# A change to a kernel

A Trainium2 kernel in raw Bass. Each change is traced through the code before it is run; then its result is given, and at the end why.

## The inputs

From the reference program:

~~~python
kernel_name = 'mk_adj_seq_d2_adj_r2_1f9991'
~~~

The reference program's inputs, by name, type and shape:

~~~text
x: float32 [16, 512, 256]
adj: int32 [16, 512, 512]
L0_gnn_Wq: float32 [2, 128, 256]
L0_gnn_bq: float32 [2, 128]
L0_gnn_Wk: float32 [2, 128, 256]
L0_gnn_bk: float32 [2, 128]
L0_gnn_Wc: float32 [2, 256, 256]
L0_gnn_ln_g: float32 [2, 256]
L0_gnn_ln_b: float32 [2, 256]
L1_gnn_Wq: float32 [256, 256]
L1_gnn_bq: float32 [256]
L1_gnn_Wk: float32 [256, 256]
L1_gnn_bk: float32 [256]
L1_gnn_Wv: float32 [256, 256]
L1_gnn_bv: float32 [256]
L1_gnn_Wo: float32 [256, 256]
L1_gnn_bo: float32 [256]
L1_gnn_gamma: float32 [256]
L1_gnn_beta: float32 [256]
~~~

## The kernel

This version passes the check below. Parts that the changes do not touch are left out, as marked.

~~~python
from contextlib import ExitStack
import concourse.bass as bass
from concourse import mybir
P = 128
NB, N, D = 16, 512, 256
F = 128
H, HD = 8, 32
NT = N // P
DC = D // P
LN_EPS = 1e-5
L0_SCALE = float(F) ** -0.5
L1_SCALE = float(HD) ** -0.5
MASKED = -1e30
ALL_MASKED = 1e28
BIG = 3e38
LOOP_SLOTS = [("H", 2, "i"), ("L", 1, "i+1"), ("H", 3, "i"), ("H", 4, "i"), ("H", 5, "i"), ("L", 0, "i+2"),
              ("H", 6, "i"), ("H", 7, "i"), ("H", 0, "i+1"), ("H", 1, "i+1")]
LOOPS = NB - 2
TAIL_SLOTS = ([("H", 2, "i"), ("L", 1, "i+1")] + [("H", h, "i") for h in range(3, 8)]
              + [("H", h, "i+1") for h in range(8)])
AHEAD = 3
LOOP_JOBS = [
    ("V", 1, "i", 0, (0, 1)),
    ("X", 0, "i+2", 0, (0, 2)),
    ("M", None, "i+2", 0, (3,)),
    ("QK", 1, "i+2", 0, (4, 5)),
    ("AV", 1, "i+1", 1, (6, 7, 8, 9)),
    ("OG", 1, "i", 0, (11, 13, 16)),
    ("N", None, "i+1", 1, (11,)),
    ("M", None, "i+2", 1, (11,)),
    ("R", None, "i", 0, (13,)),
    ("X2", 0, "i+1", 0, (14, 15)),
    ("XW", 0, "i+2", 0, (16, 18)),
    ("QH", 0, "i+1", 0, (20, 21)),
    ("AV", 0, "i+2", 0, (22, 24, 24, 25)),
    ("QH", 0, "i+1", 1, (26, 28)),
    ("N", None, "i+2", 0, (27,)),
    ("X", 1, "i+2", 1, (29, 29)),
    ("R", None, "i", 1, (31,)),
    ("OG", 0, "i", 1, (31, 33, 34)),
    ("QK", 1, "i+2", 1, (32, 32)),
    ("XW", 1, "i+2", 1, (35, 39)),
    ("WO", 0, "i", 0, (37, 37)),
]
PRO_BLOCKS = [
    ([("L", 0, 0)], [("X", 0, 0, 0), ("S", 1, 0, 0), ("QK", 0, 0, 0)],
     [("XW", 1, 0, 0, (0, 0)), ("W", None, 0, 1, (1,)), ("AV", 0, 0, 0, (2, 3, 3, 3)), ("N", None, 0, 0, (3,))]),
    ([("L", 1, 0)], [("X", 1, 0, 1), ("QK", 0, 0, 1)],
     [("M", None, 1, 0, (0,)), ("XW", 1, 0, 1, (0, 0)), ("W", None, 0, 2, (1,)), ("AV", 0, 0, 1, (2, 3, 3, 3)), ("X", 1, 1, 0, (3, 3)), ("N", None, 0, 1, (3,)), ("M", None, 1, 1, (3,)),
      ("X2", 0, 0, 0, (3, 3)), ("QK", 1, 1, 0, (3, 3)), ("QH", 0, 0, 0, (3, 3)), ("XW", 1, 1, 0, (3, 3)),
      ("QH", 0, 0, 1, (3, 3))]),
    ([("L", 0, 1), ("H", 0, 0), ("H", 1, 0)], [],
     [("AV", 1, 1, 0, (2, 3, 4, 4)), ("N", None, 1, 0, (5,)),
      ("X", 1, 1, 1, (7, 7)), ("QK", 0, 1, 1, (9, 9)), ("XW", 1, 1, 1, (10, 11))]),
]
TAIL_JOBS = [
    ("V", 0, "i", 0, (0, 0)),
    ("AV", 1, "i+1", 1, (6, 8, 8, 9)),
    ("R", None, "i", 0, (10,)),
    ("N", None, "i+1", 1, (11,)),
    ("OG", 1, "i", 0, (11, 12, 14)),
    ("X2", 0, "i+1", 0, (13, 13)),
    ("QH", 0, "i+1", 0, (15, 16)),
    ("QH", 1, "i+1", 1, (18, 19)),
    ("OG", 1, "i", 1, (26, 28, 29)),
    ("R", None, "i", 1, (26,)),
    ("V", 0, "i+1", 0, (30, 31)),
    ("WO", 0, "i", 0, (33, 35)),
    ("R", None, "i+1", 0, (42,)),
    ("OG", 0, "i+1", 0, (43, 45, 48)),
    ("R", None, "i+1", 1, (59,)),
    ("OG", 0, "i+1", 1, (59, 59, 59)),
    ("WO", 1, "i+1", 0, (59, 59)),
]
PARTS = {"AV": 4, "OG": 3, "R": 1, "N": 1, "S": 1, "W": 1, "M": 1}
DVE_TILES, LAST_DVE_TILES = (3,), (1, 3)
def graph_attention(nc, x, adj, l0, l1, out):
    fp32, fp16, bf16, i32 = mybir.dt.float32, mybir.dt.float16, mybir.dt.bfloat16, mybir.dt.int32
    ALU, ACT = mybir.AluOpType, mybir.ActivationFunctionType
# ... lines 80 to 83 left out
    with ctx:
        def sb(name, shape, dt=fp32):
            return ctx.enter_context(nc.sbuf_tensor(name, shape, dt))
        def sem(name):
            return ctx.enter_context(nc.semaphore(name))
# ... lines 89 to 94 left out
        wo1 = sb("wo1", [P, DC, D])
        bq0 = sb("bq0", [P, 2])
        bk0 = sb("bk0", [P, 2])
        bq1 = sb("bq1", [P, DC])
        bk1 = sb("bk1", [P, DC])
        gain_c = sb("gain_c", [P, 2, DC])
        shift_c = sb("shift_c", [P, 2, DC])
        bx1 = sb("bx1", [P, D], fp16)
        mean_64 = sb("mean_64", [P, P], fp16)
        bv1 = sb("bv1", [P, D])
        gain = sb("gain", [P, 3, D])
        shift = sb("shift", [P, 3, D])
# ... lines 107 to 117 left out
        kt0 = sb("kt0", [P, 2, N], fp16)
        xw = sb("xw", [P, 2, NT, D], fp16)
        pt_l = sb("pt_l", [P, 2, NT, N], fp16)
        y_l = sb("y_l", [P, NT, D])
        xt2 = sb("xt2", [P, 2, DC, N], fp16)
        parts = sb("parts", [P, DC, 4, N], fp16)
        stack = sb("stack", [P, H, 2, N], fp16)
        v1 = sb("v1", [P, NT, D])
        pt_h = sb("pt_h", [P, 4, NT, N])
        rb = sb("rb", [P, N])
# ... lines 128 to 138 left out
        r_h = sb("r_h", [P, 4, NT])
        r_wide = ot[:, 1].rearrange("p (t h d) -> p t h d", t=NT, h=4)
        stats = {s: sb(f"stats_{s}", [P, NT, 6]) for s in "LF"}
        moments = {s: sb(f"moments_{s}", [P, NT, 2]) for s in "LF"}
        minus_mean = {s: sb(f"minus_mean_{s}", [P, NT]) for s in "LF"}
        var_eps = {s: sb(f"var_eps_{s}", [P, NT]) for s in "LF"}
        rstd = {s: sb(f"rstd_{s}", [P, NT]) for s in "LF"}
        shift_wide = rb[:].rearrange("p (l c n) -> p l c n", l=2, c=DC)
        bo1 = ot[:, 1, 0:D]
        adj_spare = mask_h[:].rearrange("p t n -> p (t n)").bitcast(i32).rearrange("p (t n) -> p t n", t=2)
        raw_flat = pt_h[:].rearrange("p h t n -> p (h t n)")
        raw, at = {}, 0
        for name, width in (("wq0", 2 * DC * F), ("wk0", 2 * DC * F), ("wc0", 2 * DC * D),
                            ("wq1", DC * D), ("wk1", DC * D), ("wv1", DC * D)):
            raw[name] = raw_flat[:, at:at + width]
            at += width
        ps_s = [ctx.enter_context(nc.psum_tensor(f"ps_s{n}", [P, N], fp32)) for n in range(2)]
        ps_t = [ctx.enter_context(nc.psum_tensor(f"ps_t{n}", [P, NT, P], fp32)) for n in range(2)]
        ps_j = [[ctx.enter_context(nc.psum_tensor(f"ps_j{a}{h}", [P, N], fp32)) for h in range(2)]
                for a in range(2)]
        bounce = nc.dram_tensor("bounce", [DC, 4, HD, 4, N], fp16).ap()
        weights_in = sem("weights_in")
        ident_zero, ident_in, half_in = sem("ident_zero"), sem("ident_in"), sem("half_in")
        mean_in, bo_added, bx1_hi = sem("mean_in"), sem("bo_added"), sem("bx1_hi")
        pt_lo_ready, xw_hi = sem("pt_lo_ready"), sem("xw_hi")
        x_in, adj_in = sem("x_in"), sem("adj_in")
        mask0_ready, mask1_ready = sem("mask0_ready"), sem("mask1_ready")
        maskh_ready = [sem(f"maskh{r}_ready") for r in range(NT)]
        scores_done, masked, exps = sem("scores_done"), sem("masked"), sem("exps")
        transposed, copied_act, copied_dve = sem("transposed"), sem("copied_act"), sem("copied_dve")
        done = {j: sem(f"{j}_done") for j in
                ("X", "QK", "AV", "XW", "X2", "Q", "K", "V", "O", "RB", "WO")}
        xt_hi, qk_hi, xt2_hi = sem("xt_hi"), sem("qk_hi"), sem("xt2_hi")
        xt_ready, qk_ready, xw_ready = sem("xt_ready"), sem("qk_ready"), sem("xw_ready")
        xt2_ready, v_ready = sem("xt2_ready"), sem("v_ready")
        weights0_in, biases_in, wide_ready = sem("weights0_in"), sem("biases_in"), sem("wide_ready")
        bias_sums, bias_ready = sem("bias_sums"), sem("bias_ready")
        scaled, weights_hi, weights_ready = sem("scaled"), sem("weights_hi"), sem("weights_ready")
        hi_ready = {j: sem(f"{j}_hi_ready") for j in "QK"}
        lo_ready = {j: sem(f"{j}_lo_ready") for j in "QK"}
        bounced = [sem(f"bounced{c}") for c in range(DC)]
        stacked = [sem(f"stacked{c}") for c in range(DC)]
        rinv_ready, r_l_ready = sem("rinv_ready"), sem("r_l_ready")
        sum_f_ready, r_h_ready, r_wide_ready = sem("sum_f_ready"), sem("r_h_ready"), sem("r_wide_ready")
        rb_ready, ot_ready = sem("rb_ready"), sem("ot_ready")
        y_ready = {s: sem(f"y_ready_{s}") for s in "LF"}
        stats_ready = {s: sem(f"stats_ready_{s}") for s in "LF"}
        aggregated = {s: sem(f"aggregated_{s}") for s in "LF"}
        moments_ready = {s: sem(f"moments_ready_{s}") for s in "LF"}
        rstd_ready = {s: sem(f"rstd_ready_{s}") for s in "LF"}
        normed = {s: sem(f"normed_{s}") for s in "LF"}
        gained = {s: sem(f"gained_{s}") for s in "LF"}
        ln_done = {s: sem(f"ln_done_{s}") for s in "LF"}
        xres_ready, out_stored = sem("xres_ready"), sem("out_stored")
        last_rows, last_stored = sem("last_rows"), sem("last_stored")
        waits_passed = sem("waits_passed")
        FIRST = 2
        N_WEIGHTS0_IN = 2 + 3 + 3
        N_BIASES_IN = 5
        N_WEIGHTS_IN = 2 + 2 * 3
        def slots_before(i):
            return sum(len(slots) for slots, _, _ in PRO_BLOCKS) + len(LOOP_SLOTS) * i
        LAST_SLOTS = slots_before(LOOPS) + len(TAIL_SLOTS) - H
        def by_dve(q, r):
            return r in (LAST_DVE_TILES if isinstance(q, int) and q >= LAST_SLOTS else DVE_TILES)
        def copied(q, r):
            mine = [t for t in range(NT) if by_dve(q, t) == by_dve(q, r)]
            before = q * (len(DVE_TILES) if by_dve(q, r) else NT - len(DVE_TILES))
            if isinstance(q, int) and q >= LAST_SLOTS:
                more = (q - LAST_SLOTS) * (len(LAST_DVE_TILES) - len(DVE_TILES))
                before += more if by_dve(q, r) else -more
            return copied_dve if by_dve(q, r) else copied_act, before + mine.index(r) + 1
        def early(count, n):
            return isinstance(count, int) and count < n
        def settle(eng):
            eng.sem_inc(waits_passed, 1)
        def program(walk, loop):
            q, last = 0, []
            for n, (slots, pre, jobs) in enumerate(PRO_BLOCKS):
                after = ("H", 2, 0) if n == len(PRO_BLOCKS) - 1 else None
                walk(block(q, slots, pre=pre, jobs=jobs, last=last, after=after))
                q += len(slots)
                last += [row[:4] for row in (*pre, *jobs)]
            def named(rows, i):
                graph_of = {"i": i, "i+1": i + 1, "i+2": i + 2}
                return [tuple(graph_of.get(v, v) if isinstance(v, str) else v for v in row) for row in rows]
            def before_loop_body(i):
                return [("WO", 0, i - 1, 0), ("XW", 1, i + 1, 1)]
# ... lines 227 to 232 left out
        class block:
            def __init__(self, q0, slots, pre=(), jobs=(), last=(), before=False, after=None):
                self.q0, self.slots, self.before, self.after = q0, slots, before, after
                self.n = len(slots) * NT
                in_bank = {pair: (name, b, l) for name, pair, b, l in last if pair is not None}
                self.pre, self.jobs = [], {}
                for name, pair, b, l in pre:
# ... lines 240 to 246 left out
            def tile(self, k):
                s, r = k // NT, k % NT
                if s < len(self.slots):
                    return (self.q0 + s, r, *self.slots[s])
                return None if self.after is None else (self.q0 + s, r, *self.after)
            def tiles_at(self, k, ahead):
                first = not self.before and k == 0
                ks = range(0 if first else k + ahead, k + ahead + 1)
                return [t for t in map(self.tile, ks) if t is not None]
            def slot_of(self, kind, n, b):
                for s, (kind_, n_, b_) in enumerate(self.slots):
                    same_graph = b is b_ or (isinstance(b, int) and isinstance(b_, int) and b == b_)
                    if (kind_, n_) == (kind, n) and same_graph:
                        return self.q0 + s
                return self.q0 - 1
            def late_jobs(self, k):
                got = list(self.jobs.get(k - 1, ()))
                return got + (list(self.jobs.get(k, ())) if k >= self.n - 1 else [])
        PART_PAIRS = ((0, 0), (0, 1), (1, 0))
# ... lines 266 to 277 left out
        def _(sp):
            def load_adj(b, h):
                if not early(b, 1):
                    sp.wait_ge(mask0_ready, 2 * b + h)
                    settle(sp)
                dst = adj_spare if early(b, 1) and h == 1 else adj_t[:]
                sp.dma_start(dst, adj_v[b][:, 2 * h:2 * h + 2]).then_inc(adj_in, 16)
# ... lines 285 to 291 left out
            for name, src in (("wq1", l1["Wq"]), ("wk1", l1["Wk"]), ("wv1", l1["Wv"])):
                sp.dma_start(raw[name].rearrange("p (c e) -> p c e", c=DC),
                             src.rearrange("(c p) e -> p c e", p=P)).then_inc(weights0_in, 16)
            for dst, src in ((bq0, l0["bq"]), (bk0, l0["bk"]), (bq1, l1["bq"]), (bk1, l1["bk"])):
                sp.dma_start(dst[:], src).then_inc(biases_in, 16)
            load_adj(0, 0)
            load_adj(0, 1)
            sp.dma_start(bv1[:], l1["bv"].partition_broadcast(P)).then_inc(biases_in, 16)
            sp.dma_start(wo1[:], l1["Wo"].rearrange("(c p) e -> p c e", p=P)).then_inc(weights_in, 16)
            sp.dma_start(bo1, l1["bo"].partition_broadcast(P)).then_inc(weights_in, 16)
# ... lines 302 to 304 left out
            def load_x(b):
                sp.wait_ge(y_ready["L"], 2 * (2 * (b - 1) + 1))
                settle(sp)
                sp.dma_start(x0[:], x_v[b]).then_inc(x_in, 16)
            def copy_mask1(b):
                if not early(b, 1):
                    for r in range(NT):
                        sp.wait_ge(maskh_ready[r], 16 * b)
                        settle(sp)
                sp.wait_ge(mask0_ready, 2 * (b + 1))
                settle(sp)
                sp.dma_start(mask_a1[:], mask_a0[:]).then_inc(mask1_ready, 16)
            def copy_maskh(b, tiles, each):
                for r in range(NT):
                    sp.wait_ge(masked, tiles + each * (r + 1))
                    settle(sp)
                    sp.wait_ge(mask1_ready, 16 * (b + 1))
                    settle(sp)
                    sp.dma_start(mask_h[:, r], mask_a1[:, r]).then_inc(maskh_ready[r], 16)
            def stack_parts(c, b, tiles):
# ... lines 325 to 335 left out
                for s in range(4):
                    qa, ka = s // 2, 2 + s % 2
                    for dst, a in ((0, qa), (1, ka)):
                        sp.dma_start(stack[HD * s:HD * s + HD, 4 * c:4 * c + 4, dst, :],
                                     bounce[c, :, :, a, :].rearrange("g d n -> d g n")).then_inc(stacked[c], 16)
            load_adj(1, 0)
# ... lines 342 to 366 left out
        def _(pool):
# ... lines 368 to 373 left out
            def rstd_of(s, c):
                pool.wait_ge(moments_ready[s], c + 1)
                pool.tensor_tensor(rstd[s][:], var_eps[s][:], minus_half[:], ALU.pow).then_inc(rstd_ready[s], 1)
            def gain_and_shift(s, c, y, norm, dst):
                g = gain[:, norm:norm + 1, :].to_broadcast([P, NT, D])
                h = shift[:, norm:norm + 1, :].to_broadcast([P, NT, D])
                pool.tensor_tensor(dst[:], y[:], g, ALU.mult).then_inc(gained[s], 1)
                pool.wait_ge(gained[s], c + 1)
                pool.tensor_tensor(dst[:], dst[:], h, ALU.add).then_inc(ln_done[s], 1)
            def layer_norm_l0(b, l, dst):
                rstd_of("L", 2 * b + l)
                pool.wait_ge(normed["L"], 2 * b + l + 1)
                gain_and_shift("L", 2 * b + l, y_l, l, dst)
            def residual(b):
                pool.wait_ge(ln_done["L"], 2 * b + 2)
                settle(pool)
                pool.tensor_copy(y_f[:], x2[:]).then_inc(xres_ready, 1)
            def finish(b):
# ... lines 392 to 394 left out
                for t in range(NT):
                    last = pool.tensor_scalar(y_f[:, t], y_f[:, t], minus_mean["F"][:, t:t + 1],
                                              rstd["F"][:, t:t + 1], ALU.add, ALU.mult)
                last.then_inc(normed["F"], 1)
                pool.wait_ge(normed["F"], b + 1)
# ... lines 400 to 403 left out
            pool.wait_ge(weights_in, 16 * N_WEIGHTS_IN)
            pool.tensor_tensor(shift[:, 1], shift[:, 1], bo1, ALU.add).then_inc(bo_added, 1)
            pool.wait_ge(bo_added, 1)
            layer_norm_l0(0, 0, x1)
# ... lines 408 to 420 left out
        def _(pe):
            def bank(pair, half, before):
                name, b, l = before or (None, None, None)
                if name == "S":
                    pe.wait_ge(bias_ready, 1)
                if name == "X":
                    pe.wait_ge(xt_ready, 2 * (2 * b + l) + half + 1)
                if name == "QK":
                    pe.wait_ge(qk_ready, 2 * (2 * b + l) + half + 1)
                if name == "XW":
                    pe.wait_ge(xw_ready, 2 * (2 * b + l) + half + 1)
                if name == "AV":
                    pe.wait_ge(y_ready["L"], 2 * (2 * b + l) + half + 1)
# ... lines 434 to 460 left out
            def split_product(dst, lhs, rhs, chunks=DC, more=False):
                terms = [(a, c, e) for e in range(chunks) for a, c in PART_PAIRS]
                for n, (a, c, e) in enumerate(terms):
                    last = pe.matmul(dst, lhs(a, e), rhs(c, e), start=n == 0,
                                     stop=n == len(terms) - 1 and not more)
                return last
            def transposes(q, r, kind, n, b, before_last):
                pe.wait_ge(exps, NT * q + r + 1)
                if before_last is not None and before_last[2] == "L":
                    q_, r_, _, l, b_ = before_last
                    pe.wait_ge(pt_lo_ready, NT * (2 * b_ + l) + r_ + 1)
                if not early(NT * q + r, 2):
                    pe.wait_ge(*(copied(q, r - 2) if r >= 2 else copied(q - 1, r + 2)))
                for t in range(NT):
                    last = pe.transpose(ps_t[r % 2][:, t], probs[:, r, t * P:(t + 1) * P], ident[:])
                last.then_inc(transposed, 1)
            def job(name, pair, b, l, half, before, blk_):
                L = 2 * b + l
                if name == "S":
                    def shift_through(n, w, c0, shift_n):
                        for c in range(DC):
                            last = pe.matmul(ps_j[pair][1][:, n:n + 1], w(c)[:, c0:c0 + P],
                                             shift_c[:, shift_n, c:c + 1], start=c == 0, stop=c == DC - 1)
                        return last
                    bank(pair, 0, before)
                    bank(pair, 1, before)
                    pe.wait_ge(weights0_in, 16 * N_WEIGHTS0_IN)
                    pe.wait_ge(wide_ready, 1)
# ... lines 489 to 498 left out
                if name == "X":
# ... lines 500 to 503 left out
                    src = y_l if l else x0
                    out_bank = bank(pair, half, before)
                    for t in range(NT):
                        last = pe.transpose(out_bank[:, t * P:(t + 1) * P], src[:, t, half * P:(half + 1) * P], ident[:])
                    last.then_inc(done["X"], 1)
                if name == "X2":
                    if early(b, 1) and half == 0:
                        pe.wait_ge(weights_in, 16 * N_WEIGHTS_IN)
                    pe.wait_ge(normed["L"], 2 * b + 2)
                    out_bank = bank(pair, half, before)
                    for t in range(NT):
                        last = pe.transpose(out_bank[:, t * P:(t + 1) * P], y_l[:, t, half * P:(half + 1) * P], ident[:])
                    last.then_inc(done["X2"], 1)
                if name == "QK":
                    pe.wait_ge(xt_ready, 2 * L + 2)
                    if early(L, 2) and half == 0:
                        pe.wait_ge(weights_ready, L + 1)
                    out_bank = bank(pair, half, before)
                    w = (wq0, wk0)[half]
                    last = split_product(out_bank[:], lambda a, c: w[:, a, l, c], lambda a, c: xt[:, a, c])
                    last.then_inc(done["QK"], 1)
                if name == "AV":
                    r = half
                    pe.wait_ge(pt_lo_ready, NT * L + r + 1)
                    if r == 0:
                        pe.wait_ge(xw_ready, 2 * L + 2)
                    out_bank = bank(pair, r // 2, before if r % 2 == 0 else None)
                    at = (r % 2) * D
                    last = split_product(out_bank[:, at:at + D], lambda a, t: pt_l[:, a, t, r * P:(r + 1) * P],
                                         lambda a, t: xw[:, a, t], NT)
                    last.then_inc(done["AV"], 1)
                if name == "XW":
                    pe.wait_ge(xt_ready, 2 * L + 2)
                    out_bank = bank(pair, half, before)
                    for t in range(2):
                        at = (2 * half + t) * P
                        last = split_product(out_bank[:, t * D:(t + 1) * D], lambda a, c: xt[:, a, c, at:at + P],
                                             lambda a, c: wc0[:, a, l, c], more=l == 1)
                        if l == 1:
                            last = pe.matmul(out_bank[:, t * D:(t + 1) * D], mean_64[:], bx1[:],
                                             start=False, stop=True)
                    last.then_inc(done["XW"], 1)
                if name == "QH":
                    pe.wait_ge(xt2_ready, 2 * b + 2)
                    if early(b, 1) and half == 0:
                        pe.wait_ge(weights_ready, 3)
                    out_bank = bank(pair, half, before)
                    w = (wq1, wk1)[half]
                    last = split_product(out_bank[:], lambda a, c: w[:, a, c, l * P:(l + 1) * P],
                                         lambda a, c: xt2[:, a, c])
                    last.then_inc(done["QK"[half]], 1)
                if name == "V":
                    pe.wait_ge(xt2_ready, 2 * b + 2)
                    out_bank = bank(pair, half, before)
                    for t in range(2):
                        at = (2 * half + t) * P
# ... lines 560 to 562 left out
                if name == "OG":
                    g, r = l, half
                    if r < 2:
                        for tile in range(2 * r, 2 * r + 2):
                            pe.wait_ge(*copied(blk_.slot_of("H", 4 * g + 3, b), tile))
                        if r == 0:
                            pe.wait_ge(v_ready, 2 * b + 2)
                        out_bank = bank(pair, 0, before if r == 0 else None)
                        for t in range(NT):
                            for h in range(4):
                                col = (4 * g + h) * HD
                                last = pe.matmul(out_bank[h * HD:(h + 1) * HD, 2 * r * P:2 * (r + 1) * P],
                                                 v1[:, t, col:col + HD], pt_h[:, h, t, 2 * r * P:2 * (r + 1) * P],
                                                 start=t == 0, stop=t == NT - 1)
                        last.then_inc(done["O"], 1)
                    else:
                        pe.wait_ge(r_wide_ready, 2 * b + g + 1)
                        out_bank = bank(pair, 1, before)
                        for t in range(NT):
                            last = pe.transpose(out_bank[:, t * P:(t + 1) * P],
                                                r_wide[:, t].rearrange("p h d -> p (h d)"), ident[:])
                        last.then_inc(done["RB"], 1)
                if name == "WO":
                    pe.wait_ge(ot_ready, FIRST + 2 * b + 2)
                    out_bank = bank(pair, half, before)
                    for t in range(2):
                        at = (2 * half + t) * P
# ... lines 590 to 593 left out
            def walk(b_):
                for j in b_.pre:
                    job(*j, b_)
                for k in range(b_.n):
                    ahead = b_.tiles_at(k, AHEAD)
                    if k == 0 and not b_.before:
                        for t in ahead:
                            scores(*t)
                        ahead = []
                    transposes(*b_.tile(k), b_.tile(k - 2) if k >= 2 else None)
                    for t in ahead:
                        scores(*t)
                    for j in b_.jobs.get(k, ()):
                        job(*j, b_)
            pe.sem_inc(done["RB"], FIRST)
            pe.wait_ge(ident_in, 1)
            pe.wait_ge(mean_in, 1)
            program(walk, pe.Fori)
        @blk.scalar
        def _(act):
            def exp(q, r, kind, n, b):
                tile = NT * q + r
                act.wait_ge(masked, tile + 1)
                if not early(tile, 4):
                    act.wait_ge(transposed, tile - 3)
                nm, total = (nm_l, sum_l) if kind == "L" else (nm_h, sum_h)
                act.activation(probs[:, r], masked_s[:, r], ACT.Exp, bias=nm[:, n, r:r + 1], scale=-1.0,
                               accum_out=total[:, n, r:r + 1]).then_inc(exps, 1)
            def copy_tile(q, r, kind, n, b):
                act.wait_ge(transposed, NT * q + r + 1)
                dst = (pt_l[:, 0] if kind == "L" else pt_h[:, n % 4])[:, :, r * P:(r + 1) * P]
                act.activation(dst, ps_t[r % 2][:], ACT.Copy).then_inc(copied_act, 1)
            def job(name, pair, b, l, half, before, blk_):
                L = 2 * b + l
                if name == "S":
                    act.wait_ge(weights0_in, 16 * N_WEIGHTS0_IN)
                    for full, part in split_weights[0]:
                        act.activation(part(0), full, ACT.Copy).then_inc(weights_hi, 1)
                    act.wait_ge(biases_in, 16 * N_BIASES_IN)
                if name == "W":
                    act.wait_ge(scaled, l)
                    for full, part in split_weights[l]:
                        act.activation(part(0), full, ACT.Copy).then_inc(weights_hi, 1)
                if pair is None:
                    return
                bank = ps_j[pair][half % 2][:]
                if name == "X":
                    act.wait_ge(done["X"], 2 * L + half + 1)
                    act.activation(xt[:, 0, half], bank, ACT.Copy).then_inc(xt_hi, 1)
                if name == "X2":
                    act.wait_ge(done["X2"], 2 * b + half + 1)
                    act.activation(xt2[:, 0, half], bank, ACT.Copy).then_inc(xt2_hi, 1)
                if name == "QK":
                    act.wait_ge(done["QK"], 2 * L + half + 1)
                    dst, bias = ((qt0, bq0), (kt0, bk0))[half]
                    act.activation(dst[:, 0], bank, ACT.Identity, bias=bias[:, l:l + 1]).then_inc(qk_hi, 1)
                if name == "XW":
                    act.wait_ge(done["XW"], 2 * L + half + 1)
                    act.activation(xw[:, 0, 2 * half:2 * half + 2].rearrange("p t e -> p (t e)"), bank, ACT.Copy)\
                        .then_inc(xw_hi, 1)
                if name == "QH":
                    act.wait_ge(done["QK"[half]], DC * b + l + 1)
                    if not early(b, 1):
                        act.wait_ge(bounced[l], 16 * b)
                    bias = (bq1, bk1)[half]
                    act.activation(parts[:, l, 2 * half], bank, ACT.Identity, bias=bias[:, l:l + 1])\
                        .then_inc(hi_ready["QK"[half]], 1)
                if name == "OG" and half == 2:
                    g = l
                    act.wait_ge(done["RB"], FIRST + 2 * b + g + 1)
                    act.wait_ge(ot_ready, FIRST + 2 * b + g)
                    act.activation(rb[:], ps_j[pair][1][:], ACT.Copy).then_inc(rb_ready, 1)
            def walk(b_):
                for j in b_.pre:
                    job(*j, b_)
                for k in range(b_.n):
                    for t in b_.tiles_at(k, 1):
                        exp(*t)
                    copy_now(b_, k)
                    for j in b_.late_jobs(k):
                        job(*j, b_)
            def copy_now(b_, k):
                t = b_.tile(k)
                if not by_dve(*t[:2]):
                    copy_tile(*t)
            act.sem_inc(rb_ready, FIRST)
            program(walk, act.Fori)
        @blk.vector
        def _(dve):
            def mask(q, r, kind, n, b):
                tile = NT * q + r
                dve.wait_ge(scores_done, tile + 1)
                if not early(tile, 4):
                    dve.wait_ge(exps, tile - 3)
                if kind == "L":
                    if r == 0:
                        dve.wait_ge(*((mask1_ready, 16 * (b + 1)) if n else (mask0_ready, 2 * (b + 1))))
                    m, nm, scale = (mask_a0, mask_a1)[n], nm_l, L0_SCALE
                else:
                    if n == 0:
                        dve.wait_ge(maskh_ready[r], 16 * (b + 1))
                    m, nm, scale = mask_h, nm_h, L1_SCALE
                settle(dve)
                dve.tensor_tensor_reduce(out=masked_s[:, r], in0=ps_s[r % 2][:], in1=m[:, r], scale=-scale,
                                         scalar=BIG, op0=ALU.add, op1=ALU.min,
                                         accum_out=nm[:, n, r:r + 1]).then_inc(masked, 1)
            def copy_tile(q, r, kind, n, b):
                dve.wait_ge(transposed, NT * q + r + 1)
                dst = (pt_l[:, 0] if kind == "L" else pt_h[:, n % 4])[:, :, r * P:(r + 1) * P]
                dve.tensor_copy(dst, ps_t[r % 2][:]).then_inc(copied_dve, 1)
            def low_tile(q, r, kind, n, b):
                dve.wait_ge(transposed, NT * q + r + 1)
                dve.wait_ge(*copied(q, r))
                at = slice(r * P, (r + 1) * P)
                low_part(pt_l[:, 1, :, at], ps_t[r % 2][:], pt_l[:, 0, :, at], pt_lo_ready)
            def statistics(s, c, y, half):
                dve.wait_ge(y_ready[s], (FIRST if s == "F" else 0) + 2 * c + half + 1)
                for t in range(2 * half, 2 * half + 2):
                    last = dve.bn_stats(stats[s][:, t], y[:, t])
                last.then_inc(stats_ready[s], 1)
                if half == 1:
                    dve.wait_ge(stats_ready[s], 2 * c + 2)
                    settle(dve)
                    for t in range(NT):
                        last = dve.bn_aggr(moments[s][:, t], stats[s][:, t])
                    last.then_inc(aggregated[s], 1)
                    dve.wait_ge(aggregated[s], c + 1)
                    dve.tensor_scalar(minus_mean[s][:], moments[s][:, :, 0], -1.0, None, ALU.mult)
                    dve.tensor_scalar(var_eps[s][:], moments[s][:, :, 1], LN_EPS, None, ALU.add)\
                        .then_inc(moments_ready[s], 1)
            def low_part(dst, full, high, ready):
                dve.tensor_tensor(dst, full, high, ALU.subtract).then_inc(ready, 1)
            def low_weights(n):
                for m, (full, part) in enumerate(split_weights[n]):
                    dve.wait_ge(weights_hi, n * len(split_weights[n]) + m + 1)
                    last = dve.tensor_tensor(part(1), full, part(0), ALU.subtract)
                last.then_inc(weights_ready, 1)
            def make_mask(b, h):
                if h == 0 and not early(b, 1):
                    dve.wait_ge(mask1_ready, 16 * b)
                dve.wait_ge(adj_in, 16 * (2 * b + h + 1))
                settle(dve)
                src = adj_spare if early(b, 1) and h == 1 else adj_t[:]
                dve.tensor_scalar(mask_a0[:, 2 * h:2 * h + 2], src, 0.0, MASKED, ALU.is_equal,
                                  ALU.mult).then_inc(mask0_ready, 1)
            def job(name, pair, b, l, half, before, blk_):
                L = 2 * b + l
                if name == "S":
                    dve.wait_ge(weights0_in, 16 * N_WEIGHTS0_IN)
                    dve.tensor_copy(shift_wide, shift_c[:].unsqueeze(3).to_broadcast([P, 2, DC, P]))\
                        .then_inc(wide_ready, 1)
                    low_weights(0)
                    dve.wait_ge(biases_in, 16 * N_BIASES_IN)
                    dve.wait_ge(bias_sums, 1)
                    sums, wide_sums = ps_j[pair][1], ps_j[pair][0]
                    dve.tensor_tensor(bq0[:, 1:2], bq0[:, 1:2], sums[:, 0:1], ALU.add)
                    dve.tensor_tensor(bk0[:, 1:2], bk0[:, 1:2], sums[:, 1:2], ALU.add)
                    dve.tensor_tensor(bq1[:], bq1[:], sums[:, 2:4], ALU.add)
                    dve.tensor_tensor(bk1[:], bk1[:], sums[:, 4:6], ALU.add)
                    dve.tensor_copy(bx1[:], wide_sums[:, 0:D]).then_inc(bx1_hi, 1)
                    dve.wait_ge(bx1_hi, 1)
                    lower = slice(P // 2, P)
                    dve.tensor_tensor(bx1[lower], wide_sums[lower, 0:D], bx1[lower], ALU.subtract)
                    dve.tensor_tensor(bv1[:], bv1[:], wide_sums[:, D:2 * D], ALU.add).then_inc(bias_ready, 1)
                    make_mask(0, 0)
                    make_mask(0, 1)
                if name == "W":
                    names = ((("wq0", F), ("wk0", F), ("wc0", D)), (("wq1", D), ("wk1", D), ("wv1", D)))[l - 1]
                    first = DC if l == 1 else 0
                    for c in range(DC):
                        for raw_n, width in names:
                            w = raw[raw_n][:, (first + c) * width:(first + c + 1) * width]
                            last = dve.tensor_scalar(w, w, gain_c[:, l - 1, c:c + 1], None, ALU.mult)
                    last.then_inc(scaled, 1)
                    low_weights(l)
                if name == "M":
                    make_mask(b, l)
                if name in "SWM":
                    return
                if name == "N":
                    dve.wait_ge(rstd_ready["L"], L + 1)
                    for t in range(NT):
                        last = dve.tensor_scalar(y_l[:, t], y_l[:, t], minus_mean["L"][:, t:t + 1],
                                                 rstd["L"][:, t:t + 1], ALU.add, ALU.mult)
                    last.then_inc(normed["L"], 1)
                    return
                if name == "R":
                    g = l
                    G = 2 * b + g
                    dve.wait_ge(exps, NT * (blk_.slot_of("H", 4 * g + 3, b) + 1))
                    heads = slice(4 * g, 4 * g + 4)
                    dve.scalar_tensor_tensor(sum_f[:], nm_h[:, heads], ALL_MASKED, sum_h[:, heads],
                                             ALU.is_lt, ALU.mult).then_inc(sum_f_ready, 1)
                    dve.wait_ge(sum_f_ready, G + 1)
                    dve.reciprocal(r_h[:], sum_f[:]).then_inc(r_h_ready, 1)
                    dve.wait_ge(r_h_ready, G + 1)
                    dve.wait_ge(done["RB"], FIRST + G)
                    dve.tensor_copy(r_wide.rearrange("p t h d -> p h t d"),
                                    r_h[:].unsqueeze(3).to_broadcast([P, 4, NT, HD]))\
                        .then_inc(r_wide_ready, 1)
                    return
                bank = ps_j[pair][half % 2][:]
                two = bank.rearrange("p (t d) -> p t d", t=2)
                nts = slice(2 * half, 2 * half + 2)
                if name == "X":
                    dve.wait_ge(xt_hi, 2 * L + half + 1)
                    low_part(xt[:, 1, half], bank, xt[:, 0, half], xt_ready)
                if name == "X2":
                    dve.wait_ge(xt2_hi, 2 * b + half + 1)
                    low_part(xt2[:, 1, half], bank, xt2[:, 0, half], xt2_ready)
                if name == "QK":
                    dve.wait_ge(qk_hi, 2 * L + half + 1)
                    dst, bias = ((qt0, bq0), (kt0, bk0))[half]
                    dve.scalar_tensor_tensor(dst[:, 1], bank, bias[:, l:l + 1], dst[:, 0],
                                             ALU.add, ALU.subtract).then_inc(qk_ready, 1)
                if name == "XW":
                    dve.wait_ge(xw_hi, 2 * L + half + 1)
                    low_part(xw[:, 1, nts], two, xw[:, 0, nts], xw_ready)
                if name == "AV" and half % 2 == 1:
                    if half == 1:
                        dve.wait_ge(done["AV"], NT * L + 2)
                        dve.reciprocal(rinv_l[:], sum_l[:, l]).then_inc(rinv_ready, 1)
                        dve.wait_ge(rinv_ready, L + 1)
                        dve.scalar_tensor_tensor(r_l[:], nm_l[:, l], ALL_MASKED, rinv_l[:], ALU.is_lt,
                                                 ALU.mult).then_inc(r_l_ready, 1)
                        dve.wait_ge(r_l_ready, L + 1)
                        if not early(L, 1):
                            dve.wait_ge(ln_done["L"], L)
                        if l == 0:
                            dve.wait_ge(x_in, 16 * (b + 1))
                        else:
                            dve.wait_ge(ln_done["L"], 2 * b + 1)
                    dve.wait_ge(done["AV"], NT * L + half + 1)
                    src = x1 if l else x0
                    for t in range(2):
                        nt = half - 1 + t
                        last = dve.scalar_tensor_tensor(y_l[:, nt], ps_j[pair][half // 2][:, t * D:(t + 1) * D],
                                                        r_l[:, nt:nt + 1], src[:, nt], ALU.mult, ALU.add)
                    last.then_inc(y_ready["L"], 1)
                    statistics("L", L, y_l, half // 2)
                if name == "QH":
                    j = "QK"[half]
                    dve.wait_ge(hi_ready[j], DC * b + l + 1)
                    bias = (bq1, bk1)[half]
                    dve.scalar_tensor_tensor(parts[:, l, 2 * half + 1], bank, bias[:, l:l + 1],
                                             parts[:, l, 2 * half], ALU.add, ALU.subtract)\
                        .then_inc(lo_ready[j], 1)
                if name == "V":
                    dve.wait_ge(done["V"], 2 * b + half + 1)
                    dve.tensor_tensor(v1[:, nts], two, bv1[:].unsqueeze(1).to_broadcast([P, 2, D]), ALU.add)\
                        .then_inc(v_ready, 1)
                if name == "OG" and half == 2:
                    g = l
                    dve.wait_ge(done["O"], 2 * (2 * b + g + 1))
                    dve.wait_ge(rb_ready, FIRST + 2 * b + g + 1)
                    dve.tensor_tensor(ot[:, g], ps_j[pair][0][:], rb[:], ALU.mult).then_inc(ot_ready, 1)
                if name == "WO":
                    dve.wait_ge(done["WO"], 2 * b + half + 1)
                    dve.wait_ge(xres_ready, b + 1)
                    dve.tensor_tensor(y_f[:, nts], two, y_f[:, nts], ALU.add).then_inc(y_ready["F"], 1)
                    statistics("F", b, y_f, half)
            def walk(b_):
                for j in b_.pre:
                    job(*j, b_)
                for k in range(b_.n):
                    for t in b_.tiles_at(k, 2):
                        mask(*t)
                    t = b_.tile(k)
                    if by_dve(*t[:2]):
                        copy_tile(*t)
                    if t[2] == "L":
                        low_tile(*t)
                    for j in b_.late_jobs(k):
                        job(*j, b_)
            dve.sem_inc(y_ready["F"], FIRST)
            dve.sem_inc(ot_ready, FIRST)
            program(walk, dve.Fori)
            dve.wait_ge(weights_in, 16 * N_WEIGHTS_IN)
            dve.wait_ge(moments_ready["F"], NB)
            for t in range(NT):
                dve.scalar_tensor_tensor(y_f[:, t], y_f[:, t], minus_mean["F"][:, t:t + 1], gain[:, 2],
                                         ALU.add, ALU.mult).then_inc(normed["F"], 1)
            dve.wait_ge(rstd_ready["F"], NB)
            for t in range(NT):
                dve.wait_ge(normed["F"], NB - 1 + t + 1)
                dve.scalar_tensor_tensor(y_f[:, t], y_f[:, t], rstd["F"][:, t:t + 1], shift[:, 2],
                                         ALU.mult, ALU.add).then_inc(last_rows, 1)
def kernel(**inputs):
    import numpy as _np
# ... lines 883 to 887 left out
    def dram(name, a):
        a = _np.ascontiguousarray(a)
        arrays[name] = a
        return nc.dram_tensor(name, a.shape, _mybir.dt.from_np(a.dtype), kind="ExternalInput").ap()
    def arr(name):
        return _np.asarray(inputs[name])
# ... lines 894 to 918 left out
    out = nc.dram_tensor("out_dram", arrays["x_dram"].shape, _mybir.dt.float32, kind="ExternalOutput").ap()
# ... lines 920 to 923 left out
~~~

## The check

Each version is built for the chip and then run in the instruction-level simulator with its race detector on. The run must end, and the outputs must be finite and agree with the reference within bounds. A version can fail by a data race, a semaphore race, a deadlock, NaN or inf, wrong values, a read of memory that it has not written, or a refusal by the build. The simulator fills memory that was never written with NaN and refuses most reads of bytes that still belong to an earlier tile.

## Change 1, to the kernel above

~~~diff
--- before.py
+++ after.py
@@ -8,9 +8,10 @@
 NT = N // P
 DC = D // P
 LN_EPS = 1e-5
-L0_SCALE = float(F) ** -0.5
-L1_SCALE = float(HD) ** -0.5
-MASKED = -1e30
+L0_SCALE = float(F) ** -0.5 / 256
+L1_SCALE = float(HD) ** -0.5 / 256
+MASKED = -1e33
+UP = 16.0
 ALL_MASKED = 1e28
 BIG = 3e38
 LOOP_SLOTS = [("H", 2, "i"), ("L", 1, "i+1"), ("H", 3, "i"), ("H", 4, "i"), ("H", 5, "i"), ("L", 0, "i+2"),
@@ -173,6 +174,7 @@
         xt2_ready, v_ready = sem("xt2_ready"), sem("v_ready")
         weights0_in, biases_in, wide_ready = sem("weights0_in"), sem("biases_in"), sem("wide_ready")
         bias_sums, bias_ready = sem("bias_sums"), sem("bias_ready")
+        bias_added = sem("bias_added")
         scaled, weights_hi, weights_ready = sem("scaled"), sem("weights_hi"), sem("weights_ready")
         hi_ready = {j: sem(f"{j}_hi_ready") for j in "QK"}
         lo_ready = {j: sem(f"{j}_lo_ready") for j in "QK"}
@@ -628,12 +630,12 @@
                 if name == "S":
                     act.wait_ge(weights0_in, 16 * N_WEIGHTS0_IN)
                     for full, part in split_weights[0]:
-                        act.activation(part(0), full, ACT.Copy).then_inc(weights_hi, 1)
-                    act.wait_ge(biases_in, 16 * N_BIASES_IN)
+                        act.activation(part(0), full, ACT.Copy, scale=UP).then_inc(weights_hi, 1)
+                    act.wait_ge(bias_ready, 1)
                 if name == "W":
                     act.wait_ge(scaled, l)
                     for full, part in split_weights[l]:
-                        act.activation(part(0), full, ACT.Copy).then_inc(weights_hi, 1)
+                        act.activation(part(0), full, ACT.Copy, scale=UP).then_inc(weights_hi, 1)
                 if pair is None:
                     return
                 bank = ps_j[pair][half % 2][:]
@@ -649,7 +651,8 @@
                     act.activation(dst[:, 0], bank, ACT.Identity, bias=bias[:, l:l + 1]).then_inc(qk_hi, 1)
                 if name == "XW":
                     act.wait_ge(done["XW"], 2 * L + half + 1)
-                    act.activation(xw[:, 0, 2 * half:2 * half + 2].rearrange("p t e -> p (t e)"), bank, ACT.Copy)\
+                    act.activation(xw[:, 0, 2 * half:2 * half + 2].rearrange("p t e -> p (t e)"), bank, ACT.Copy,
+                                   scale=1 / UP)\
                         .then_inc(xw_hi, 1)
                 if name == "QH":
                     act.wait_ge(done["QK"[half]], DC * b + l + 1)
@@ -726,7 +729,7 @@
             def low_weights(n):
                 for m, (full, part) in enumerate(split_weights[n]):
                     dve.wait_ge(weights_hi, n * len(split_weights[n]) + m + 1)
-                    last = dve.tensor_tensor(part(1), full, part(0), ALU.subtract)
+                    last = dve.scalar_tensor_tensor(part(1), full, UP, part(0), ALU.mult, ALU.subtract)
                 last.then_inc(weights_ready, 1)
             def make_mask(b, h):
                 if h == 0 and not early(b, 1):
@@ -749,11 +752,14 @@
                     dve.tensor_tensor(bq0[:, 1:2], bq0[:, 1:2], sums[:, 0:1], ALU.add)
                     dve.tensor_tensor(bk0[:, 1:2], bk0[:, 1:2], sums[:, 1:2], ALU.add)
                     dve.tensor_tensor(bq1[:], bq1[:], sums[:, 2:4], ALU.add)
-                    dve.tensor_tensor(bk1[:], bk1[:], sums[:, 4:6], ALU.add)
-                    dve.tensor_copy(bx1[:], wide_sums[:, 0:D]).then_inc(bx1_hi, 1)
+                    dve.tensor_tensor(bk1[:], bk1[:], sums[:, 4:6], ALU.add).then_inc(bias_added, 1)
+                    dve.wait_ge(bias_added, 1)
+                    for bias in (bq0, bk0, bq1, bk1):
+                        dve.tensor_scalar(bias[:], bias[:], UP, None, ALU.mult)
+                    dve.tensor_scalar(bx1[:], wide_sums[:, 0:D], UP, None, ALU.mult).then_inc(bx1_hi, 1)
                     dve.wait_ge(bx1_hi, 1)
                     lower = slice(P // 2, P)
-                    dve.tensor_tensor(bx1[lower], wide_sums[lower, 0:D], bx1[lower], ALU.subtract)
+                    dve.scalar_tensor_tensor(bx1[lower], wide_sums[lower, 0:D], UP, bx1[lower], ALU.mult, ALU.subtract)
                     dve.tensor_tensor(bv1[:], bv1[:], wide_sums[:, D:2 * D], ALU.add).then_inc(bias_ready, 1)
                     make_mask(0, 0)
                     make_mask(0, 1)
@@ -808,7 +814,8 @@
                                              ALU.add, ALU.subtract).then_inc(qk_ready, 1)
                 if name == "XW":
                     dve.wait_ge(xw_hi, 2 * L + half + 1)
-                    low_part(xw[:, 1, nts], two, xw[:, 0, nts], xw_ready)
+                    dve.scalar_tensor_tensor(xw[:, 1, nts], two, 1 / UP, xw[:, 0, nts], ALU.mult,
+                                             ALU.subtract).then_inc(xw_ready, 1)
                 if name == "AV" and half % 2 == 1:
                     if half == 1:
                         dve.wait_ge(done["AV"], NT * L + 2)
@@ -840,7 +847,8 @@
                         .then_inc(lo_ready[j], 1)
                 if name == "V":
                     dve.wait_ge(done["V"], 2 * b + half + 1)
-                    dve.tensor_tensor(v1[:, nts], two, bv1[:].unsqueeze(1).to_broadcast([P, 2, D]), ALU.add)\
+                    dve.scalar_tensor_tensor(v1[:, nts], two, 1 / UP, bv1[:].unsqueeze(1).to_broadcast([P, 2, D]),
+                                             ALU.mult, ALU.add)\
                         .then_inc(v_ready, 1)
                 if name == "OG" and half == 2:
                     g = l
~~~

### Trace

1. The hunks in order.
- Constants: `L0_SCALE` and `L1_SCALE` divided by 256, `MASKED` -1e30 to -1e33, new `UP = 16.0`.
- New semaphore `bias_added`.
- ACT jobs S and W: `part(0)` copied with `scale=UP`. S waits on `bias_ready` in place of `biases_in`.
- ACT job XW: `scale=1 / UP` into `xw[:, 0]`.
- DVE `low_weights`: `full * UP - part(0)`.
- DVE job S: `bias_added`, four in-place multiplications of `bq0, bk0, bq1, bk1`, and `bx1` scaled in both halves.
- DVE job XW: low part from `two / UP`.
- DVE job V: `two / UP + bv1`.

2. Mask constants. `make_mask` writes `is_equal * MASKED` into `mask_a0`. The view `adj_spare` turns `mask_h` (2048 elements a partition) into two i32 tiles of 512, 4096 bytes, so the masks are 2-byte. The old -1e30 could not be finite in fp16, so bf16 is the type that fits, and -1e33 is in its range. Masked entries become 1e33 * 0.0884 / 256 = 3.45e29 for L and 1e33 * 0.1768 / 256 = 6.9e29 for H. Both exceed `ALL_MASKED = 1e28` and stay below `BIG = 3e38`. With the old -1e30 and the new scales they would be about 3.5e26, below the threshold; the constant moved with them. A fully masked row gives nm = 3.45e29, fails `is_lt`, and gets factor 0 as before. `exp` of nm minus a masked value is 0 when nm is normal. Closed.

3. Do the scores carry exactly 256? Layer-0 Q and K: `wq0`, `wk0` are multiplied by 16 in `part(0)`, and `part(1)` is `full * 16 - part(0)`, so the bank holds 16 times the product. The biases are multiplied by 16 over all columns, `bias[:]`, so both l = 0 and l = 1 agree. `qt0[:, 1]` is bank + bias - high, all at scale 16. Q times K is 256, and `-scale` divides it out. For the heads, `parts` holds 16q and 16k the same way with `bq1`, `bk1`, and `L1_SCALE` divides by 256. The contents of `split_weights` are left out. An fp16 value near 16 times an ordinary projection is far from 65504. Closed.

4. XW and V. The bank of XW for l = 1 gets `mean_64` times `bx1`; `bx1` is now `UP * wide_sums` on the upper rows and `UP * wide_sums - bx1` on `lower`, so the added term is also 16-fold. ACT writes bank / 16 to `xw[:, 0]`, DVE subtracts it from `two / 16`. `xw` has its old scale, so AV and `r_l` need nothing. The factor is a power of two, so the high and low parts use the same rounded value. For V the bank is divided by 16 and `bv1` is added at natural scale. `bv1` gets `wide_sums[:, D:2 * D]` unscaled, which fits if those sums are formed from unscaled weights. The matmul lines of V are left out.

5. Are the sums of job S natural? PE's S waits `weights0_in` and `wide_ready`, not `weights_ready` or `weights_hi`, in the printed part. The split parts would be unordered with it, so the raw fp32 weights are its source; the wide part (489 to 498) is left out. `bias_sums` therefore add at natural scale, and the multiplication by `UP` comes after the addition. Consistent.

6. Is the bias addition complete before it is multiplied? The fourth add increments `bias_added`; `dve.wait_ge(bias_added, 1)` follows. The Trainium skill says a same-engine read after write on VectorE needs a semaphore; the queue is strict FIFO and the fourth add is the last of the four writes. Each of the first three has further instructions behind it, and the wait on the last covers them. The multiplications are on four separate buffers, so none reads another's output. Column 0 of `bq0` and `bk0` comes from DMA, and `dve.wait_ge(biases_in, 16 * N_BIASES_IN)` precedes. Semaphore: one increment, one wait, outside the loop. Closed.

7. Who reads the multiplied biases? ACT QK with l = 0 reads `bias[:, 0:1]`, which DVE now writes. The old wait on `biases_in` would have left this open. The new `act.wait_ge(bias_ready, 1)` is met by the `bv1` add, issued after all four multiplications, with `bx1_hi` between. ACT S precedes QK in `pre` (X, S, QK). DVE's own QK read waits `qk_hi`, which ACT increments only past `bias_ready`; a semaphore chain covers that read. ACT QH is later on the same queue. The DMA bytes are covered through DVE's own `biases_in` wait.

8. Does the new ACT wait close a cycle? DVE needs, before `bias_ready`: `weights0_in`, all `weights_hi` of set 0, `biases_in`, `bias_sums`. ACT issues the `weights_hi` copies before the wait. Before S, DVE X needs `xt_hi` from ACT X, also earlier. `bias_sums` comes from PE S, which follows PE X and needs `wide_ready`, given by DVE before `low_weights(0)`. Its `bank(1, ...)` calls have no previous tenant: `last` is empty and X is on pair 0, as far as the partly omitted `__init__` shows. `biases_in` and `weights0_in` are DMAs, with no printed dependence on ACT QK; `load_adj(0, ·)` waits on nothing. The later PE QK waits `weights_ready`, given before the biases. No cycle.

9. `bx1` and its neighbours. `bx1_hi` is incremented by the scaled write and waited before the lower subtraction reads it. PE reads `bx1` in XW l = 1, after the first tenant change of pair 1, where `bank` waits `bias_ready`. The lower write precedes the `bv1` add on DVE. Both `wide_sums[lower]` and `bx1[lower]` start at partition 64.

10. Operand legality. Each new `scalar_tensor_tensor` has one PSUM tensor at most: `two` or `wide_sums`, with an SBUF partner; `low_weights` has SBUF only, with all tensors at partition 0. The Trainium skill says one tensor input from PSUM is allowed. Outputs go to SBUF. ACT `Copy` with an immediate scale fits out = func(scale * in + bias), and multiplying by a constant is named for that engine. `bv1` broadcast [P, 2, D] matches `two`. The name `bias` in DVE's job is reassigned in QK and QH before use.

11. Waits kept: `xw_ready`, `v_ready`, `weights_ready` each still have one increment per job, so the counts in PE, `2 * L + half + 1` included, stand. In the loop, the change alters no semaphore value of a middle trip.

12. Weighing: no fault is found. The riskiest access is ACT's first read of `bq0[:, 0:1]` after the in-place multiplication, closed by `act.wait_ge(bias_ready, 1)`. What remains is the omitted `split_weights`, V matmul, wide part of job S and part of `__init__`. The forecast is a pass.

Verdict before the run: it passes the check (chance of passing: 88 in 100).

### Result

The version passed the check. It also gave the right result on a Trainium2 chip.

## Why change 1 passed

A near version failed with a data race:

~~~text
RaceCondition: Single-core race (core 0)
READ(bq0) without proper synchronization with prior op WRITE(bq0) which is DVE instruction #11, but this READ is only synchronized with DVE instructions through #6.
Prior Instruction I-3986 : DVE TensorScalarPtr wait:S[bias_added]>=1 out=[dt.float32@bq0_set:[[2, 128], [1, 2]]] in=[dt.float32@bq0_set:[[2, 128], [1, 2]], 16] op0=AluOpType.mult reverse0=False op1=AluOpType.bypass reverse1=False apply_transpose=False is_tensor_scalar_addr=False is_scalar_tensor_tensor=False is_tensor_tensor_scan=False negate_second_output=False 
[cut]
~~~

From that version to this one:

~~~diff
--- before.py
+++ after.py
@@ -632,5 +632,5 @@
                     for full, part in split_weights[0]:
                         act.activation(part(0), full, ACT.Copy, scale=UP).then_inc(weights_hi, 1)
-                    act.wait_ge(biases_in, 16 * N_BIASES_IN)
+                    act.wait_ge(bias_ready, 1)
                 if name == "W":
                     act.wait_ge(scaled, l)
~~~

The easiest place to break is ACT's layer-0 QK read of `bias[:, l:l + 1]`. With `l = 0` that column was previously a plain DMA result, so `act.wait_ge(biases_in, 16 * N_BIASES_IN)` was enough. The change makes DVE rewrite both columns with `dve.tensor_scalar(bias[:], bias[:], UP, None, ALU.mult)`, so the read needs DVE's completion.

`act.wait_ge(bias_ready, 1)` supplies it. Its increment sits on the `bv1` add, behind all four multiplications and the `bx1_hi` wait. ACT's S job, which holds the wait, precedes QK in `pre`.

The near version keeps the `biases_in` wait. Its message names the prior write exactly: I-3986, a `bq0` multiply by 16 that waits on `bias_added`. The reading instruction is cut off, but the one line that differs is on ACT, and in the printed code only ACT and DVE read `bq0`; DVE's own QK read comes after its `bx1_hi` wait, behind the multiplications, so the read is ACT's first QK activation. It was synchronised with DVE only through #6, before write #11. DMA arrival says nothing about a later DVE rewrite: this follows from the code and the message.

In the passing version the `bias_added` wait separates the additions from the multiplications, as the Trainium skill's page on VectorE perf modes asks for a same-engine read after write.

The trace in hindsight. The forecast was right. Step 7 decided it: it said the old `biases_in` wait "would have left this open", which the near version's race confirms. Step 8 rightly found no cycle: every `weights_hi` copy of set 0 is issued before ACT's new wait. Recounted, 3.45e29 and 6.9e29 for the masked entries hold, as does 3.5e26 for the old mask in L. Step 2 is wrong in one figure: it gives about 3.5e26 for both kinds of row, but the old mask in H would be about 6.9e26, which is still below `ALL_MASKED`, so its conclusion stands. 

Steps 3, 4 and 5 rested partly on left-out lines: `split_weights`, the V matmul and the wide sums; step 8 on part of `__init__`. The pass settles that the scales agree within the check's bounds and that no cycle blocks the run; the chip result was right as well.

To carry over. When a change makes an engine rewrite in place a buffer that previously came only from DMA, check that each reader on another engine that needs the new value waits, directly or through another engine's wait, on an increment that shows the rewrite complete, such as one of the rewrite, of a later compute instruction or of a later drain of the rewriting engine, not only on the DMA's, and that this new wait closes no cycle.
